# A change to a kernel

A Trainium2 kernel in raw Bass. Each change is traced through the code before it is run; then its result is given, and at the end why.

## The inputs

From the reference program:

~~~python
kernel_name = 'mk_gps_d2_gnn_r16_a4d18e'
~~~

The reference program's inputs, by name, type and shape:

~~~text
x: float32 [3125, 256]
src: int32 [50000]
dst: int32 [50000]
edge_attr_384: float32 [50000, 384]
L0_gnn_Wq: float32 [256, 256]
L0_gnn_bq: float32 [256]
L0_gnn_Wk: float32 [256, 256]
L0_gnn_bk: float32 [256]
L0_gnn_Wv: float32 [256, 256]
L0_gnn_bv: float32 [256]
L0_gnn_Wskip: float32 [256, 256]
L0_gnn_bskip: float32 [256]
L0_gnn_Wgate: float32 [1, 768]
L0_gnn_bgate: float32 [1]
L0_gnn_ln_w: float32 [256]
L0_gnn_ln_b: float32 [256]
L0_gnn_prelu_a: float32 []
L0_mix_Wqkv: float32 [256, 768]
L0_mix_Wproj: float32 [256, 256]
L0_mix_bproj: float32 [256]
L0_mix_ln_g: float32 [256]
L0_mix_ln_b: float32 [256]
L0_mix_Wg1: float32 [256, 64]
L0_mix_bg1: float32 [64]
L0_mix_Wg2: float32 [64, 256]
L0_mix_bg2: float32 [256]
L0_ffn_Wr: float32 [256, 8]
L0_ffn_br: float32 [8]
L0_ffn_W1: float32 [8, 256, 256]
L0_ffn_b1: float32 [8, 256]
L0_ffn_g1: float32 [8, 256]
L0_ffn_be1: float32 [8, 256]
L0_ffn_m1: float32 [8, 256]
L0_ffn_v1: float32 [8, 256]
L0_ffn_W2: float32 [8, 256, 256]
L0_ffn_b2: float32 [8, 256]
L0_ffn_g2: float32 [8, 256]
L0_ffn_be2: float32 [8, 256]
L0_ffn_m2: float32 [8, 256]
L0_ffn_v2: float32 [8, 256]
L0_ffn_Wo: float32 [8, 256, 256]
L0_ffn_bo: float32 [8, 256]
L1_gnn_W_edge: float32 [256, 384]
L1_gnn_b_edge: float32 [256]
L1_gnn_W_node: float32 [256, 256]
L1_gnn_b_node: float32 [256]
L1_gnn_base_weight: float32 [256, 256]
L1_gnn_spline_weight: float32 [256, 256, 7]
L1_gnn_spline_scaler: float32 [256, 256]
L1_mix_w_qkv: float32 [768, 256, 5]
L1_mix_bn_gamma: float32 [768]
L1_mix_bn_beta: float32 [768]
L1_mix_w_dw: float32 [768, 1, 5]
L1_mix_w_pw: float32 [768, 32, 1]
L1_mix_w_res: float32 [256, 512, 1]
L1_mix_b_res: float32 [256]
L1_ffn_W1: float32 [256, 1024]
L1_ffn_b1: float32 [1024]
L1_ffn_Wg: float32 [1024, 8]
L1_ffn_bg: float32 [8]
L1_ffn_Wd: float32 [8, 1024, 256]
L1_ffn_bd: float32 [8, 256]
~~~

## The kernel

This version passes the check below. Parts that the changes do not touch are left out, as marked.

~~~python
from contextlib import ExitStack
import numpy as np
import concourse.bass as bass
from concourse import mybir
from concourse.alu_op_type import AluOpType as ALU
F32 = mybir.dt.float32
I32 = mybir.dt.int32
BF16 = mybir.dt.bfloat16
ACT = mybir.ActivationFunctionType
AX = mybir.AxisListType
P = 128
N = 3125
NT = -(-N // P)
NP = NT * P
F = 256
FT = F // P
U = 5
TU = NT // U
CW = NP // 10
NC = NP // CW
E = 50000
G = 2
UN = 4
ROW_TILES = 4
ET = -(-E // P) + G
ET += -ET % ROW_TILES
EP = ET * P
# ... lines 28 to 32 left out
LINES = 64
# ... lines 34 to 39 stand in the diff
ED = 384
EC = ED // P
BIG = 1.0e30
LN_EPS = 1e-5
# ... lines 44 to 55 left out
        self.eng, self.sem, self.n, self.base = eng, sem, 0, 0
# ... lines 57 to 67 left out
        self.nc, self.name, self.ctx = nc, name, ExitStack()
# ... lines 69 to 72 left out
    def sb(self, name, shape, dt=F32):
        return self.ctx.enter_context(self.nc.sbuf_tensor(f"{self.name}_{name}", shape, dt))
    def gather_sem(self, name):
        return self.nc.alloc_semaphore(f"{self.name}_{name}")
    def sem(self, name):
        return self.ctx.enter_context(self.nc.semaphore(f"{self.name}_{name}"))
# ... lines 79 to 82 left out
        def _(sp):
            start = used[0]
            for i, n in enumerate(used):
                if i + 1 == len(used) or used[i + 1] != n + 1:
                    sp.sem_clear(range(start, n + 1))
                    start = used[i + 1] if i + 1 < len(used) else None
# ... lines 89 to 99 left out
def layer_norm(nc, name, src, rows, cols, ident, banks, spread=None):
# ... lines 101 to 105 left out
        transposed, copied, own = st.sem("transposed"), st.sem("copied"), st.sem("own")
# ... lines 107 to 127 left out
            def _(pe):
                for tt in range(TU):
                    for u in range(U):
                        pe.wait_ge(rows_ready, tt * U + u + 1)
                        pe.wait_ge(copied, (tt * U + u) * FT + FT)
                        for f in range(FT):
                            nc.tensor.transpose(banks[u][:, f * P:(f + 1) * P],
                                                rows[:, bass.ds(tt * U + u, 1), f * P:(f + 1) * P],
                                                ident[:]).then_inc(transposed, 1)
            @block.scalar
            def _(act):
                act.sem_inc(copied, U * FT)
                act.wait_ge(var_ready, 1)
                nc.scalar.activation(rstd[:], mv[:, :, 1], ACT.Sqrt).then_inc(std_ready, 1)
                with act.Fori(0, TU) as tt:
                    for u in range(U):
                        act.wait_ge(transposed, (tt * U + u) * FT + FT)
                        for f in range(FT):
                            to = cols[:, f, bass.ds((tt * U + u) * P, P)]
                            nc.scalar.activation(to, banks[u][:, f * P:(f + 1) * P], ACT.Copy).then_inc(copied, 1)
# ... lines 148 to 152 left out
        rows = st.sb("rows", [P, U, n, F])
        loaded, product, added = st.sem("loaded"), st.sem("product"), st.sem("added")
# ... lines 155 to 185 left out
            def _(dve):
                dve.sem_inc(added, U)
                with dve.Fori(0, TU) as tt:
                    for u in range(U):
                        dve.wait_ge(stored[u], (tt + 1) * (16 * n))
                        for j in range(n):
                            dve.wait_ge(product, (tt * U + u) * n + j + 1)
                            nc.vector.tensor_tensor(rows[:, u, j], bank(u * n + j), b[:, j], ALU.add).then_inc(added, 1)
def constants(nc, a, m, banks):
    R = ET // ROW_TILES
    ALL = ROW_TILES * NT
    PARTS = -(-STEPS // 512)
    with Stage(nc, "const") as st:
# ... lines 199 to 207 left out
        peak = st.sb("peak", [ALL, 2])
# ... lines 209 to 215 stand in the diff
        packed = m.xT[0:1].rearrange("p f n -> p (f n)")[:, 2 * LINE_WIDE:2 * LINE_WIDE + 1024].rearrange("p (k n) -> p k n", k=2)
        edges, nodes, filled, made = st.sem("edges"), st.sem("nodes"), st.sem("filled"), st.sem("made")
        ends_loaded, halved = st.sem("ends_loaded"), st.sem("halved")
        own, tables, turned, lines, used = (st.sem(x) for x in ("own", "tables", "turned", "lines", "used"))
        def part(j):
            return slice(j * 512, min(STEPS, (j + 1) * 512))
        with nc.Block() as block:
            @block.sync
            def _(sp):
                sp.dma_start(dst_i[:], a["dst_tiles"]).then_inc(edges, 16)
                for half in range(2):
                    sp.dma_start(lines_i[half * LINES:(half + 1) * LINES], a["dst_lines"]).then_inc(ends_loaded, 16)
                sp.dma_start(m.src[:], a["src_tiles"]).then_inc(nodes, 16)
                sp.dma_start(m.x[:], a["x"].rearrange("(t p) f -> p t f", p=P)).then_inc(nodes, 16)
                sp.wait_ge(nodes, 32)
# ... lines 231 to 262 left out
            def _(dve):
# ... lines 264 to 291 left out
                c(nc.vector.tensor_tensor_scan(ends, ones, count, 0.0, ALU.mult, ALU.add))
# ... lines 293 to 299 stand in the diff
                c(nc.vector.scalar_tensor_tensor(shift, tile_no[0:1], float(1 << PACK), shift, ALU.mult, ALU.add))
                c(nc.vector.tensor_copy(step, shift))
                c(nc.vector.tensor_tensor(step[:, 1:NT], shift[:, 1:NT], shift[:, 0:NT - 1], ALU.subtract))
# ... lines 303 to 309 stand in the diff
                    dve.wait_ge(lines, j + 1)
                    c(nc.vector.scalar_tensor_tensor(packed[:, j % 2, 0:w], number[0:1, part(j)], float(G),
# ... lines 312 to 341 left out
def step_at(eng, m, s):
    v = eng.value_load(m.steps[0:1, bass.ds(s, 1)])
    why = "the steps are made of tiles that exist"
    t = eng.snap(eng.bass.s_assert_within(v >> PACK, 0, NT - 1, skip_runtime_bounds_check_because=why))
    i = eng.snap(eng.bass.s_assert_within(v & ((1 << PACK) - 1), 0, ET - G, skip_runtime_bounds_check_because=why))
    return t, i
def word_at(eng, m, s):
    return eng.value_load(m.steps[0:1, bass.ds(s, 1)])
def node_tile(eng, v):
    return eng.snap(eng.bass.s_assert_within(v >> PACK, 0, NT - 1,
                                             skip_runtime_bounds_check_because="the steps are made of tiles that exist"))
def edge_tile(eng, v):
    return eng.snap(eng.bass.s_assert_within(v & ((1 << PACK) - 1), 0, ET - G,
# ... lines 355 to 364 stand in the diff
        ix = st.sb("ix", [P, RING * G], I32)
        in_x = NT * F // (G * 2 * F)
        qv_x = m.x[:].rearrange("p t f -> p (t f)")[:, 0:in_x * G * 2 * F].rearrange("p (u g f) -> p u g f", u=in_x, g=G)
        qv_more = st.sb("qv", [P, RING - in_x, G, 2 * F])
# ... lines 369 to 381 stand in the diff
            @block.sync
            def _(sp):
# ... lines 384 to 389 stand in the diff
                        t, i = step_at(sp, m, r * RING + u)
# ... lines 391 to 398 left out
                        sp.dma_start(m.d_v[u % UN][:, bass.ds(i, G), :], qv(u)[:, :, F:2 * F]).then_inc(stored[u], 16)
# ... lines 400 to 414 stand in the diff
                    for u in range(RING):
                        pool.wait_ge(index, r * RING + (u + 1))
# ... lines 417 to 424 left out
            def _(pe):
                pe.wait_ge(k_loaded, 16)
                def spread_out(r, u):
# ... lines 428 to 434 stand in the diff
                    t, i = step_at(pe, m, r * RING + u)
                    pe.wait_ge(hots, r * RING + (u + 1 + UN))
                    pe.wait_ge(freed, r * RING + (u + 1 + RING - UN))
                    for g in range(G):
# ... lines 439 to 465 stand in the diff
                    dve.wait_ge(k_made, r * RING + (u + 1))
                    nc.vector.tensor_scalar(hotT[:, u % UN], numbers(u), m.node[:, bass.ds(t, 1)], None, ALU.is_equal).then_inc(hots, 1)
                def score(r, u, more):
# ... lines 469 to 472 left out
                    nc.vector.tensor_tensor(qk[:, u % 2].rearrange("p (g f) -> p g f", g=G), qv(u)[:, :, 0:F],
                                            banks[u % UN][:, 0:G * F].rearrange("p (g f) -> p g f", g=G), ALU.mult).then_inc(freed, 1)
# ... lines 475 to 480 left out
                    nc.vector.tensor_reduce(dot[:, u % 2], qk[:, u % 2].rearrange("p (g h d) -> p g h d", g=G, h=HEADS),
                                            AX.X, ALU.add).then_inc(reduced, 1)
# ... lines 483 to 485 left out
                    at = m.scores[:, :, bass.ds(i, G)]
                    nc.vector.tensor_tensor(at, at, dot[:, u % 2].rearrange("p g h -> p h g"), ALU.add).then_inc(scored, 1)
                last = last_round(dve, m, RING)
                for u in range(2):
# ... lines 490 to 500 stand in the diff
    ROW = TR * P
    with Stage(nc, "largest") as st:
        dst = st.sb("dst", [R, 3, ROW], I32)
        S = st.sb("S", [R, HEADS, ROW])
        wide = st.sb("V", [P, HEADS, ROW])
        V = wide[0:R]
        W = st.sb("W", [R, HEADS, ROW])
# ... lines 508 to 515 left out
        loaded, own, rows, scans, turned, done, backs, kept = (
            st.sem(x) for x in ("loaded", "own", "rows", "scans", "turned", "done", "backs", "kept"))
        with nc.Block() as block:
            @block.sync
            def _(sp):
                for j, x in enumerate(("dst_scan", "before_scan", "after_scan")):
                    sp.dma_start(dst[:, j], a[x]).then_inc(loaded, 16)
                sp.wait_ge(loaded, 48)
# ... lines 524 to 545 left out
            def _(act):
                for b in range(TR):
                    act.wait_ge(backs, b + 1)
                    nc.scalar.activation(m.probs[:].rearrange("p (r b) h -> p b r h", b=TR)[:, b],
                                         banks[b][:, 0:HEADS * R].rearrange("p (h r) -> p r h", h=HEADS), ACT.Copy)
            @block.vector
            def _(dve):
# ... lines 553 to 568 left out
                for j, (seen, out) in enumerate(((S, V), (V, W))):
# ... lines 570 to 582 left out
                    dve.wait_ge(turned, 3 * j + 3)
# ... lines 584 to 588 left out
                dve.sem_inc(done, 1)
        unordered_scores(nc, a, m, st, S, wide)
def unordered_scores(nc, a, m, st, S, wide):
# ... lines 592 to 599 stand in the diff
    ix = st.sb("ix", [P, 1], I32)
    got = st.sb("got", [P, HEADS])
    named, kept, arrived, used, maxed, stored, own, indexed, taken, gathers = (
        st.sem(x) for x in ("named", "rows_kept", "arrived", "used", "maxed", "stored", "own2", "indexed", "taken", "gathers"))
    gathered = st.gather_sem("gathered")
    rows_begun = st.sem("rows_begun")
    with nc.Block() as block:
        @block.sync
        def _(sp):
            with sp.If(sp.value_load(m.unsorted[0:1, 0:1], min_val=0, max_val=1) > 0):
                sp.dma_start(m.d_rows, S[:].rearrange("r h e -> r (h e)")).then_inc(kept, 16)
# ... lines 611 to 617 stand in the diff
                sp.dma_start(m.d_best.rearrange("(t p) h -> p t h", p=P), best[:]).then_inc(stored, 16)
# ... lines 619 to 634 left out
        def _(dve):
            with dve.If(dve.value_load(m.unsorted[0:1, 0:1], min_val=0, max_val=1) > 0):
# ... lines 637 to 642 left out
                with dve.Fori(0, R) as r:
                    dve.wait_ge(arrived, r * 32 + 32)
                    nc.vector.tensor_copy(mask[:, 0], to[:]).then_inc(own, 1)
                    dve.wait_ge(own, r * (4 * NT + 1) + (start + 1))
                    dve.sem_inc(rows_begun, 1)
                    with dve.Fori(0, NT) as t:
                        done = r * (4 * NT + 1) + t * 4 + (start + 1)
# ... lines 650 to 656 stand in the diff
                        b = best[:, bass.ds(t, 1), :]
                        nc.vector.tensor_tensor(b, b, row_best[:].unsqueeze(1), ALU.max).then_inc(own, 1)
                        dve.wait_ge(own, done + 4)
# ... lines 660 to 662 left out
                with dve.Fori(0, ET) as j:
                    dve.wait_ge(gathered, j * 16 + 16)
                    nc.vector.tensor_copy(m.probs[:, bass.ds(j, 1), :], got[:].unsqueeze(1)).then_inc(taken, 1)
def attention_sums(nc, a, m, banks):
    WIDE = F + HEADS
    with Stage(nc, "attend") as st:
# ... lines 669 to 673 left out
        weighted, multiplied, kept, hots, copied, own = (
            st.sem(x) for x in ("weighted", "multiplied", "kept", "hots", "copied", "own"))
        diff, exps, free, x_loaded = st.sem("diff"), st.sem("exps"), st.sem("free"), st.sem("x_loaded")
        arrived = [st.sem(f"arrived{u}") for u in range(UN)]
        with nc.Block() as block:
# ... lines 679 to 691 stand in the diff
                act.wait_ge(diff, 3)
                nc.scalar.activation(m.probs[:], m.probs[:], ACT.Exp, scale=float(HD) ** -0.5).then_inc(exps, 1)
                def distance(word, u, g):
                    t, i = node_tile(act, word), edge_tile(act, word)
                    nc.scalar.activation(far[:, u, g * P:(g + 1) * P], m.node_no[:, bass.ds(t * P, P)], ACT.Abs,
                                         bias=minus[:, bass.ds(i + g, 1)]).then_inc(own, 1)
                def one_hot(r, u):
                    act.wait_ge(own, r * (UN * G) + (G * u + G))
                    act.wait_ge(multiplied, r * UN + (u + 1))
                    nc.scalar.activation(hot[:, u], far[:, u], ACT.Relu, scale=-1.0, bias=1.0).then_inc(hots, 1)
# ... lines 702 to 781 left out
            def _(pe):
                with pe.Fori(0, rounds_of(pe, m)) as r:
                    for u in range(UN):
                        s = pe.snap(r * UN + u)
                        pe.wait_ge(hots, s + (1 + UN))
                        pe.wait_ge(copied, s + 1)
                        pe.wait_ge(weighted, s + (1 + UN))
                        pe.wait_ge(kept, s + 1)
                        for g in range(G):
# ... lines 791 to 921 stand in the diff
    with Stage(nc, "mix") as st:
# ... lines 923 to 926 left out
        gate = st.sb("gate", [P, 2, CW])
        folded, wq_kept, gained, b1_made, own, own_pool = (
# ... lines 929 to 935 stand in the diff
                    nc.tensor.matmul(banks[7][:, 0:GH], m.mix_ln[:, 1, f:f + 1].to_broadcast([P, P]), m.wg1[:, f], start=f == 0, stop=f == FT - 1)
# ... lines 937 to 1038 left out
def node_layers(nc, a, m, banks):
# ... lines 1040 to 1044 left out
    with Stage(nc, "nodes") as st:
        W = st.sb("W", [P, XQ, 3, FT, F])
# ... lines 1047 to 1054 left out
        top = st.sb("top", [P, U])
        total = st.sb("total", [P, U])
# ... lines 1057 to 1073 left out
        loaded, own, std_bn, scales, x_biased, own_pool = (
            st.sem(x) for x in ("loaded", "own", "std_bn", "scales", "x_biased", "own_pool"))
        wload = [st.sem(f"wload{e}") for e in range(XQ)]
        hid, relu, outs, summed, begun = (st.sem(x) for x in ("hid", "relu", "outs", "summed", "begun"))
# ... lines 1078 to 1080 left out
        logits, zs, exps, w_ready, turned_w, kept_w, biased = (
            st.sem(x) for x in ("logits", "zs", "exps", "w_ready", "turned_w", "kept_w", "biased"))
# ... lines 1083 to 1116 left out
            def _(pool):
                for p in range(TU):
                    nc.gpsimd.tensor_tensor(m.x[:, tiles(p)], m.x[:, tiles(p)], bproj.unsqueeze(1).to_broadcast([P, U, F]), ALU.add).then_inc(x_biased, 1)
                for p in range(TU):
                    pool.wait_ge(var_a, p + 1)
                    nc.gpsimd.memset(m.sums[:, tiles(p)], 0.0)
# ... lines 1123 to 1377 left out
        ix = st.sb("ix", [P, UN * G], I32)
# ... lines 1379 to 1383 left out
        loaded, index, made, ready, multiplied, kept, biased = (
            st.sem(x) for x in ("w", "index", "made", "ready", "multiplied", "kept", "biased"))
# ... lines 1386 to 1392 left out
            def _(sp):
                sp.dma_start(w[:], a["gnn1_wedge"]).then_inc(loaded, 16)
                sp.dma_start(b[:], a["gnn1_bedge"]).then_inc(loaded, 16)
                with sp.Fori(0, rounds_of(sp, m)) as r:
                    for u in range(UN):
                        t, i = step_at(sp, m, r * UN + u)
                        sp.wait_ge(made, r * UN + (u + 1))
                        sp.sem_inc(free, 1)
                        sp.dma_start(eT[:, u], a["edges"][:, bass.ds(i, G)]).then_inc(arrived[u], 16)
            @block.scalar
            def _(act):
                with act.Fori(0, rounds_of(act, m)) as r:
                    for u in range(UN):
                        t, i = step_at(act, m, r * UN + u)
                        act.wait_ge(ready, r * UN + (u + 1))
                        nc.scalar.activation(ix[:, u * G:(u + 1) * G], m.src[:, bass.ds(i, G)], ACT.Copy).then_inc(index, 1)
# ... lines 1409 to 1466 left out
                def project(r, u):
                    pe.wait_ge(arrived[u], r * 16 + 16)
                    pe.wait_ge(biased, r * UN + u)
                    for g in range(G):
                        for c in range(EC):
                            mm = nc.tensor.matmul(banks[u][:, g * F:(g + 1) * F], eT[:, u, g, c], w[:, c], start=c == 0, stop=c == EC - 1)
                    mm.then_inc(made, 1)
# ... lines 1474 to 1497 left out
KS = 7
def spline_layer(nc, a, m, banks):
    SETS = 3
# ... lines 1501 to 1509 left out
        wide = st.sb("wide", [P, SETS, KS, FT * P])
        spl = st.sb("spl", [P, SETS, KS, FT * P])
        loaded, turned, copied, own, own_act, parts, bases, made, added, knots = (
            st.sem(x) for x in ("loaded", "turned", "copied", "own", "own_act", "parts", "bases", "made", "added", "knots"))
        with nc.Block() as block:
            @block.sync
            def _(sp):
                for to, x in ((wb, "base_w"), (ws, "spline_w"), (scaler, "spline_scaler")):
                    sp.dma_start(to[:], a[x]).then_inc(loaded, 16)
                sp.wait_ge(loaded, 48)
# ... lines 1520 to 1633 left out
        loaded, own, own_act = st.sem("loaded"), st.sem("own"), st.sem("own_act")
        (sq_done, root, lns, ln, scaled, turned, tcopied, h_made, h_kept, h_seen, var_in, var_out, tables) = (
            st.sem(x) for x in ("sq", "root", "lns", "ln", "scaled", "turned", "tcopied", "h_made", "h_kept", "h_seen",
                                "var_in", "var_out", "tables"))
# ... lines 1638 to 1646 left out
            def _(sp):
                for to, x in ((w[:], "ball_w"), (gb[:], "ball_bn"), (wdw[:], "ball_wdw"), (mix[:, :, 1], "ball_wpw"),
                              (wres[:], "ball_wres"), (bres[:], "ball_bres")):
                    sp.dma_start(to, a[x]).then_inc(loaded, 16)
                sp.wait_ge(loaded, 16 * 6)
# ... lines 1652 to 1888 left out
        before = st.sb("before", [P, P])
# ... lines 1890 to 1894 left out
        top = st.sb("top", [P, NT])
        total = st.sb("total", [P, NT])
# ... lines 1897 to 1908 left out
        rows = m.rows[:].rearrange("p t f -> p (t f)")
# ... lines 1910 to 1912 left out
        loaded, own, hid, gelu, logits, z_kept, turned_z, zs, exps, chosen, counted, placed, named, made = (
            st.sem(x) for x in ("loaded", "own", "hid", "gelu", "logits", "z_kept", "turned_z", "zs", "exps", "chosen", "counted",
                                "placed", "named", "made"))
        experts, turned, staged, x_stored = (st.sem(x) for x in ("experts", "turned", "staged", "x_stored"))
# ... lines 1917 to 2077 left out
        turned2, copied, y_made, done = (st.sem(x) for x in ("turned2", "copied", "y_made", "done"))
# ... lines 2079 to 2128 left out
            def _(act):
                for j in range(SLOTS):
                    for q in range(2):
                        act.wait_ge(turned2, 2 * j + q + 1)
                        if j >= U:
                            act.wait_ge(y_made, j - U + 1)
                        nc.scalar.activation(hS[:, j % U * HID + q * HALF:j % U * HID + (q + 1) * HALF], banks[j % 2 * 2 + q][:, 0:HALF],
                                             ACT.Copy).then_inc(copied, 1)
# ... lines 2137 to 2150 left out
def network(nc, a, out):
    ctx = ExitStack()
    with ctx:
        m = Memory()
        def sb(name, shape, dt=F32):
            return ctx.enter_context(nc.sbuf_tensor(name, shape, dt))
        m.psum = ctx.enter_context(nc.psum_tensor("bank", [P, 8 * 512], F32))
        banks = [m.psum[:, i * 512:(i + 1) * 512] for i in range(8)]
        m.out = out
        m.ident = sb("ident", [P, P])
        m.zeros = sb("zeros", [P, 512])
        m.x = sb("x", [P, NT, F])
        m.rows = sb("rows", [P, NT, F])
        m.xT = sb("xT", [P, FT, NP])
        edge_ctx = ctx.enter_context(ExitStack())
        m.sums = edge_ctx.enter_context(nc.sbuf_tensor("sums", [P, NT, F + HEADS], F32))
        step_ctx = edge_ctx.enter_context(ExitStack())
        area, m.node, m.src, m.dst, m.rounds, m.unsorted = (
            step_ctx.enter_context(nc.sbuf_tensor(name, shape, dt)) for name, shape, dt in (
# ... lines 2170 to 2173 left out
        m.node_no, m.steps = m.area[:, 0:NP], m.area[0:1, NP:NP + STEPS].bitcast(I32)
        m.wnode = m.area[:, 2 * U * F:2 * U * F + FT * F].rearrange("p (f n) -> p f n", f=FT)
        m.wskip, m.wproj = (m.area[:, NP + 3 * U * F + k * FT * F:NP + 3 * U * F + (k + 1) * FT * F].rearrange("p (f n) -> p f n", f=FT)
# ... lines 2177 to 2182 stand in the diff
        m.d_steps = nc.dram_tensor("steps_copy", (1, STEPS), I32, kind="Internal").ap()
# ... lines 2184 to 2190 left out
        with nc.sbuf_tensor("probs", [P, ET, HEADS], F32) as m.probs, nc.sbuf_tensor("scores", [P, HEADS, ET], F32) as m.scores:
# ... lines 2192 to 2194 left out
            largest_scores(nc, a, m, banks)
# ... lines 2196 to 2213 stand in the diff
        spline_layer(nc, a, m, banks)
        edge_ctx.close()
# ... lines 2216 to 2231 left out
    src = np.concatenate([f["src"], np.zeros(EP - E, np.int32)])
# ... lines 2233 to 2293 left out
~~~

## The check

Each version is built for the chip and then run in the instruction-level simulator with its race detector on. The run must end, and the outputs must be finite and agree with the reference within bounds. A version can fail by a data race, a semaphore race, a deadlock, NaN or inf, wrong values, a read of memory that it has not written, or a refusal by the build. The simulator fills memory that was never written with NaN and refuses most reads of bytes that still belong to an earlier tile.

## Change 1, to the kernel above

~~~diff
--- before.py
+++ after.py
@@ -34,6 +34,8 @@
 LINE_WIDE = (LINE + 1) * P
 assert LINES * LINE >= ET and LINES * 2 == P and NP < 1 << 16
 RING = 8
+FIRST, SHIFT, SECOND = 5, 3, NT // 2
+FEWEST = {UN: 2, RING: FIRST + SHIFT + SECOND + 2}
 STEPS = (NT * -(-ET // G) // RING + 2) * RING
 HEADS = 4
 HD = F // HEADS
@@ -209,7 +211,7 @@
         work = st.sb("work", [1, 8, NT])
         count_i = st.sb("count_i", [1, NT], I32)
         number = st.sb("number", [NT, STEPS])
-        begun = st.sb("begun", [NT, STEPS])
+        begun = m.rows[0:NT].rearrange("p t f -> p (t f)")[:, 0:STEPS]
         columns = st.sb("columns", [NT, 2])
         lines_i = m.xT[:].rearrange("p f n -> p (f n)")[:, 0:LINE_WIDE].bitcast(I32)
         lines_f = m.xT[:].rearrange("p f n -> p (f n)")[:, LINE_WIDE:2 * LINE_WIDE]
@@ -293,7 +295,7 @@
                 for k, many in enumerate((UN, RING)):
                     for j in range(2):
                         c(nc.vector.tensor_scalar(m.rounds[:, 2 * k + j:2 * k + j + 1], ends[:, NT - 1:NT],
-                                                  float(many - 1 - j * many), None, ALU.add))
+                                                  float(many - 1 - j * many), float((FEWEST[many] - j) * many), ALU.add, ALU.max))
                     c(nc.vector.tensor_scalar(m.rounds[:, 2 * k:2 * k + 2], m.rounds[:, 2 * k:2 * k + 2], many.bit_length() - 1, None, ALU.arith_shift_right))
                 c(nc.vector.tensor_tensor(begin, ends, count, ALU.subtract))
                 c(nc.vector.scalar_tensor_tensor(shift, begin, -float(G), first, ALU.mult, ALU.add))
@@ -303,7 +305,7 @@
                 dve.sem_inc(tables, 1)
                 dve.wait_ge(turned, 7)
                 c(nc.vector.tensor_copy(columns[:], banks[4][0:NT, 0:2]))
-                c(nc.vector.tensor_scalar(begun[:], number[:], columns[:, 0:1], None, ALU.is_ge))
+                c(nc.vector.tensor_scalar(begun, number[:], columns[:, 0:1], None, ALU.is_ge))
                 dve.sem_inc(tables, 1)
                 for j in range(PARTS):
                     w = min(STEPS, (j + 1) * 512) - j * 512
@@ -355,10 +357,10 @@
                                              skip_runtime_bounds_check_because="the steps are made of tiles that exist"))
 def last_round(eng, m, many=UN):
     at = 3 if many == RING else 1
-    return eng.value_load(m.rounds[0:1, at:at + 1], min_val=1, max_val=STEPS // many - 1)
+    return eng.value_load(m.rounds[0:1, at:at + 1], min_val=FEWEST[many] - 1, max_val=STEPS // many - 1)
 def rounds_of(eng, m, many=UN):
     at = 2 if many == RING else 0
-    return eng.value_load(m.rounds[0:1, at:at + 1], min_val=NT // many, max_val=STEPS // many)
+    return eng.value_load(m.rounds[0:1, at:at + 1], min_val=FEWEST[many], max_val=STEPS // many)
 def edge_scores(nc, a, m, banks):
     with Stage(nc, "scores") as st:
         k = st.sb("k", [P, NT, F])
@@ -369,13 +371,25 @@
         hotT = st.sb("hotT", [P, UN, G * P])
         qk = st.sb("qk", [P, 2, G * F])
         dot = st.sb("dot", [P, 2, G, HEADS])
+        wk, wv = (m.vec[:, 2 * k:2 * k + 2] for k in range(2))
+        x_tile = wk.rearrange("p f n -> p (f n)").rearrange("p (k f n) -> p k f n", k=2, f=FT)
+        ekv = m.vec[:, 4:8].rearrange("p (u k) f -> p u (k f)", u=2)
+        top = st.sb("top", [P, FT])
+        again = st.sb("again", [P, NT])
+        total = st.sb("total", [P, FT])
+        kT = m.rows[:].rearrange("p t f -> p (t f)").rearrange("p (f n) -> p f n", f=FT)
         freed, reduced, index, spread, hots, k_made, scored = (
             st.sem(x) for x in ("freed", "reduced", "index", "spread", "hots", "k_made", "scored"))
+        (w_loaded, product, kT_kept, shift, exps, own, spread_in, spread_root, front_made, ekv_kept, back_made) = (
+            st.sem(x) for x in ("w_loaded", "product", "kT_kept", "shift", "exps", "own", "spread_in", "spread_root",
+                                "front_made", "ekv_kept", "back_made"))
+        tiled = st.sem("tiled")
+        steps_saved = st.sem("steps_saved")
         k_loaded, gathers, seen = st.sem("k_loaded"), st.sem("gathers"), st.sem("seen")
         stored = [st.sem(f"stored{u}") for u in range(RING)]
         gathered = [st.gather_sem(f"gathered{g}") for g in range(RING * G)]
         def numbers(u):
-            return banks[UN + u % UN][:, 0:G * P]
+            return banks[UN + u % 2][:, 0:G * P]
         def qv(u):
             return qv_x[:, u] if u < in_x else qv_more[:, u - in_x]
         with nc.Block() as block:
@@ -384,6 +398,9 @@
                 for u in range(RING):
                     sp.sem_inc(stored[u], 16)
                 sp.dma_start(k[:], m.d_k.rearrange("(t p) f -> p t f", p=P)).then_inc(k_loaded, 16)
+                sp.dma_start(wk, a["mix_wk"]).then_inc(w_loaded, 16)
+                sp.dma_start(wv, a["mix_wv"]).then_inc(w_loaded, 16)
+                sp.dma_start(m.d_steps, m.steps).then_inc(steps_saved, 16)
                 rounds = rounds_of(sp, m, RING)
                 with sp.Fori(0, rounds) as r:
                     for u in range(RING):
@@ -400,15 +417,57 @@
                 for u in range(RING):
                     sp.wait_ge(stored[u], rounds * 16 + 16)
                     sp.sem_inc(seen, 1)
+                sp.wait_ge(steps_saved, 16)
             @block.scalar
             def _(act):
                 act.sem_inc(freed, RING)
-                with act.Fori(0, rounds_of(act, m, RING)) as r:
+                act.sem_inc(kT_kept, FT)
+                act.sem_inc(ekv_kept, 1)
+                def sources(r, u):
+                    s = act.snap(r * RING + u)
+                    t, i = step_at(act, m, s)
+                    act.wait_ge(freed, s + 1)
+                    nc.scalar.activation(ix[:, u * G:(u + 1) * G], m.src[:, bass.ds(i, G)], ACT.Copy).then_inc(index, 1)
+                def take_tile(t):
+                    act.wait_ge(front_made, t + 1)
+                    nc.scalar.activation(x_tile[:, 0], kT[:, :, bass.ds(t * P, P)], ACT.Copy).then_inc(tiled, 1)
+                    nc.scalar.activation(x_tile[:, 1], m.xT[:, :, bass.ds(t * P, P)], ACT.Copy).then_inc(tiled, 1)
+                def keep_front(t, u):
+                    act.wait_ge(front_made, t + 2)
+                    act.wait_ge(back_made, t + 1)
+                    nc.scalar.activation(ekv[:, u], banks[6][:], ACT.Copy).then_inc(ekv_kept, 1)
+                for u in range(RING):
+                    sources(0, u)
+                with act.Fori(0, FIRST) as n:
                     for u in range(RING):
-                        s = act.snap(r * RING + u)
-                        t, i = step_at(act, m, s)
-                        act.wait_ge(freed, s + 1)
-                        nc.scalar.activation(ix[:, u * G:(u + 1) * G], m.src[:, bass.ds(i, G)], ACT.Copy).then_inc(index, 1)
+                        sources(n + 1, u)
+                        if u % 2:
+                            j = u // 2
+                            act.wait_ge(product, n * 4 + (j + 1))
+                            nc.scalar.activation(kT[:, j % 2, bass.ds((n * 2 + j // 2) * CW, CW)], banks[6 + j % 2][:, 0:CW], ACT.Copy).then_inc(kT_kept, 1)
+                with act.Fori(FIRST + 1, FIRST + SHIFT) as r:
+                    for u in range(RING):
+                        sources(r, u)
+                for c in range(FT):
+                    act.wait_ge(shift, c + 1)
+                    nc.scalar.activation(kT[:, c, 0:N], kT[:, c, 0:N], ACT.Exp, bias=top[:, c:c + 1],
+                                         accum_out=total[:, c:c + 1]).then_inc(exps, 1)
+                for u in range(RING):
+                    sources(FIRST + SHIFT, u)
+                with act.Fori(0, SECOND) as n:
+                    for u in range(RING):
+                        sources(n + (FIRST + SHIFT + 1), u)
+                        if u in (0, 4):
+                            take_tile(n * 2 + u // 4)
+                        if u in (2, 6):
+                            keep_front(n * 2 + u // 4, u // 4)
+                with act.Fori(FIRST + SHIFT + SECOND + 1, rounds_of(act, m, RING)) as r:
+                    for u in range(RING):
+                        sources(r, u)
+                take_tile(NT - 1)
+                keep_front(NT - 1, 0)
+                act.wait_ge(spread_in, 1)
+                nc.scalar.activation(m.twice[:], m.twice[:], ACT.Sqrt).then_inc(spread_root, 1)
             @block.gpsimd
             def _(pool):
                 with pool.Fori(0, rounds_of(pool, m, RING)) as r:
@@ -428,7 +487,7 @@
                     t, i = step_at(pe, m, r * RING + u)
                     line = pe.snap(i >> LINE_BITS)
                     at = pe.snap((i & (LINE - 1)) * P)
-                    pe.wait_ge(hots, r * RING + (u + 1))
+                    pe.wait_ge(hots, r * RING + (u + 1 + UN - 2))
                     nc.tensor.matmul(numbers(u), m.pick[:, bass.ds(line, 1)].to_broadcast([P, P]),
                                      m.lines[:, bass.ds(at, G * P)], start=True, stop=True).then_inc(spread, 1)
                 def keys(r, u):
@@ -439,27 +498,77 @@
                         mm = nc.tensor.matmul(banks[u % UN][:, g * F:(g + 1) * F], hotT[:, u % UN, g * P:(g + 1) * P],
                                               k[:, bass.ds(t, 1), :].rearrange("p t f -> p (t f)"), start=True, stop=True)
                     mm.then_inc(k_made, 1)
+                def project(n, j):
+                    pe.wait_ge(w_loaded, 32)
+                    pe.wait_ge(kT_kept, n * 4 + (j + 1))
+                    for f in range(FT):
+                        mm = nc.tensor.matmul(banks[6 + j % 2][:, 0:CW], wk[:, f, j % 2 * P:(j % 2 + 1) * P],
+                                              m.xT[:, f, bass.ds((n * 2 + j // 2) * CW, CW)], start=f == 0, stop=f == FT - 1)
+                    mm.then_inc(product, 1)
+                def front(t):
+                    pe.wait_ge(tiled, 2 * t + 2)
+                    pe.wait_ge(ekv_kept, t + 1)
+                    for c in range(FT):
+                        nc.tensor.transpose(banks[6][:, c * P:(c + 1) * P], x_tile[:, 0, c], m.ident[:])
+                    for f in range(FT):
+                        mm = nc.tensor.matmul(banks[6][:, F:2 * F], x_tile[:, 1, f], wv[:, f], start=f == 0, stop=f == FT - 1)
+                    mm.then_inc(front_made, 1)
+                def back(t, u):
+                    pe.wait_ge(ekv_kept, t + 2)
+                    for c in range(FT):
+                        mm = nc.tensor.matmul(banks[7][:, c * P:(c + 1) * P], ekv[:, u, c * P:(c + 1) * P],
+                                              ekv[:, u, F + c * P:F + (c + 1) * P], start=False, stop=False)
+                    mm.then_inc(back_made, 1)
+                def step(r, u):
+                    if u + UN - 1 < RING:
+                        spread_out(r, u + UN - 1)
+                    else:
+                        spread_out(r + 1, u + UN - 1 - RING)
+                    keys(r, u)
                 last = last_round(pe, m, RING)
                 for u in range(UN - 1):
                     spread_out(0, u)
-                with pe.Fori(0, last) as r:
+                with pe.Fori(0, FIRST) as r:
                     for u in range(RING):
-                        if u + UN - 1 < RING:
-                            spread_out(r, u + UN - 1)
-                        else:
-                            spread_out(r + 1, u + UN - 1 - RING)
-                        keys(r, u)
+                        step(r, u)
+                        if u % 2:
+                            project(r, u // 2)
+                with pe.Fori(FIRST, FIRST + SHIFT) as r:
+                    for u in range(RING):
+                        step(r, u)
+                pe.wait_ge(kT_kept, 2 + 4 * FIRST)
+                nc.tensor.matmul(banks[7][:, 0:F], m.zeros[:, 0:P], m.zeros[:, 0:F], start=True, stop=False)
+                with pe.Fori(0, SECOND) as n:
+                    for u in range(RING):
+                        step(n + (FIRST + SHIFT), u)
+                        if u in (1, 5):
+                            front(n * 2 + u // 4)
+                        if u in (4, 7):
+                            back(n * 2 + u // 4, u // 4)
+                with pe.Fori(FIRST + SHIFT + SECOND, last) as r:
+                    for u in range(RING):
+                        step(r, u)
+                front(NT - 1)
                 for u in range(RING):
                     if u + UN - 1 < RING:
                         spread_out(last, u + UN - 1)
                     keys(last, u)
+                back(NT - 1, 0)
+                nc.tensor.matmul(banks[7][:, 0:F], m.zeros[:, 0:P], m.zeros[:, 0:F], start=False, stop=True).then_inc(back_made, 1)
             @block.vector
             def _(dve):
                 dve.sem_inc(hots, UN)
                 dve.sem_inc(k_made, UN)
                 dve.sem_inc(reduced, 2)
                 dve.sem_inc(scored, 1)
+                dve.sem_inc(back_made, 2)
+                dve.sem_inc(front_made, 1)
                 nc.vector.memset(m.scores[:], 0.0).then_inc(scored, 1)
+                c_ = Chain(dve, own)
+                c_(nc.vector.memset(m.context[:], 0.0))
+                c_(nc.vector.reciprocal(again[:], m.twice[:]))
+                c_(nc.vector.scalar_tensor_tensor(m.twice[:], m.twice[:], -LN_EPS, again[:], ALU.add, ALU.mult))
+                nc.vector.tensor_scalar(m.twice[:], m.twice[:], LN_EPS, None, ALU.add).then_inc(spread_in, 1)
                 def one_hot(r, u):
                     t, i = step_at(dve, m, r * RING + u)
                     dve.wait_ge(spread, r * RING + (u + 1))
@@ -490,11 +599,27 @@
                     t, i = step_at(dve, m, u)
                     dve.wait_ge(spread, u + 1)
                     nc.vector.tensor_scalar(hotT[:, u % UN], numbers(u), m.node[:, bass.ds(t, 1)], None, ALU.is_equal).then_inc(hots, 1)
-                with dve.Fori(0, last) as r:
+                with dve.Fori(0, FIRST + 1) as r:
+                    for u in range(RING):
+                        score(r, u, True)
+                dve.wait_ge(kT_kept, 2 + 4 * FIRST)
+                for c in range(FT):
+                    nc.vector.tensor_reduce(top[:, c:c + 1], kT[:, c, 0:N], AX.X, ALU.max, negate=True).then_inc(shift, 1)
+                with dve.Fori(FIRST + 1, last) as r:
                     for u in range(RING):
                         score(r, u, True)
                 for u in range(RING):
                     score(last, u, False)
+                B = HD // 2
+                dve.wait_ge(exps, FT)
+                c_(nc.vector.reciprocal(total[:], total[:]))
+                dve.wait_ge(spread_root, 1)
+                c_(nc.vector.reciprocal(m.twice[:], m.twice[:]))
+                dve.wait_ge(back_made, 2 + NT + 1)
+                for c in range(FT):
+                    for b in range(P // B):
+                        at = slice(b * B, (b + 1) * B)
+                        nc.vector.tensor_scalar(m.context[at, c, at], banks[7][at, c * P + b * B:c * P + (b + 1) * B], total[at, c:c + 1], None, ALU.mult)
 def largest_scores(nc, a, m, banks):
     TR = ROW_TILES
     R = ET // TR
@@ -592,8 +717,8 @@
     R, _, ROW = S.shape
     node_of = st.sb("node_of", [P, NT])
     to = st.sb("to", [P, ROW], I32)
-    mask = st.sb("mask", [P, 2, ROW])
-    row = st.sb("row", [P, HEADS, ROW])
+    mask = m.x[:].rearrange("p t f -> p (t f)")[:, 0:2 * ROW].rearrange("p (k n) -> p k n", k=2)
+    row = m.x[:].rearrange("p t f -> p (t f)")[:, 2 * ROW:(2 + HEADS) * ROW].rearrange("p (h n) -> p h n", h=HEADS)
     best = st.sb("best", [P, NT, HEADS])
     row_best = st.sb("row_best", [P, HEADS])
     index = st.sb("index", [P, ET], I32)
@@ -611,7 +736,7 @@
                 sp.wait_ge(kept, 16)
                 with sp.Fori(0, R) as r:
                     sp.wait_ge(used, r + 1)
-                    sp.dma_start(row[:].rearrange("p h e -> p (h e)"),
+                    sp.dma_start(row.rearrange("p h e -> p (h e)"),
                                  m.d_rows[bass.ds(r, 1), :].to_broadcast([P, HEADS * ROW])).then_inc(arrived, 16)
                     sp.dma_start(to[:], a["dst_scan"][bass.ds(r, 1), :].to_broadcast([P, ROW])).then_inc(arrived, 16)
                 sp.wait_ge(maxed, 1)
@@ -650,7 +775,7 @@
                         nc.vector.tensor_scalar(mask[:, 1], mask[:, 0], node_of[:, bass.ds(t, 1)], -BIG,
                                                 ALU.not_equal, ALU.mult).then_inc(own, 1)
                         dve.wait_ge(own, done + 1)
-                        nc.vector.tensor_tensor(wide[:], row[:], mask[:, 1].unsqueeze(1).to_broadcast([P, HEADS, ROW]), ALU.add).then_inc(own, 1)
+                        nc.vector.tensor_tensor(wide[:], row, mask[:, 1].unsqueeze(1).to_broadcast([P, HEADS, ROW]), ALU.add).then_inc(own, 1)
                         dve.wait_ge(own, done + 2)
                         nc.vector.tensor_reduce(row_best[:], wide[:], AX.X, ALU.max).then_inc(own, 1)
                         dve.wait_ge(own, done + 3)
@@ -679,13 +804,21 @@
             @block.sync
             def _(sp):
                 sp.dma_start(m.x[:], a["x"].rearrange("(t p) f -> p t f", p=P)).then_inc(x_loaded, 16)
+                for to, x in ((m.wqT, "mix_wqT"), (m.wg1, "mix_wg1"), (m.wg2, "mix_wg2"), (m.bg1, "mix_bg1"), (m.bg2, "mix_bg2"), (m.mix_ln, "mix_ln")):
+                    sp.dma_start(to[:], a[x]).then_inc(x_loaded, 16)
+                for j, x in enumerate(("gnn_bskip", "gnn_ln_w", "gnn_ln_b", "mix_bproj")):
+                    sp.dma_start(m.vec[:, j], a[x]).then_inc(x_loaded, 16)
+                sp.dma_start(m.vec[:, 4:7], a["gnn_wgate"]).then_inc(x_loaded, 16)
+                sp.dma_start(m.vec[:, 7], a["gnn1_bnode"]).then_inc(x_loaded, 16)
+                sp.dma_start(m.bgate[:], a["gnn_bgate"]).then_inc(x_loaded, 16)
+                sp.dma_start(m.slope[:], a["gnn_slope"]).then_inc(x_loaded, 16)
                 with sp.Fori(0, rounds_of(sp, m)) as r:
                     for u in range(UN):
                         t, i = step_at(sp, m, r * UN + u)
                         sp.wait_ge(weighted, r * UN + (u + 1))
                         sp.sem_inc(free, 1)
                         sp.dma_start(v[:, u], m.d_v[u][:, bass.ds(i, G), :]).then_inc(arrived[u], 16)
-                sp.wait_ge(x_loaded, 16)
+                sp.wait_ge(x_loaded, 16 * 15)
             @block.scalar
             def _(act):
                 act.sem_inc(multiplied, UN)
@@ -791,131 +924,6 @@
                             mm = nc.tensor.matmul(banks[u][:, 0:WIDE], hot[:, u, g * P:(g + 1) * P], pv[:, u, g],
                                                   start=g == 0, stop=g == G - 1)
                         mm.then_inc(multiplied, 1)
-def linear_attention(nc, a, m, banks):
-    B = 32
-    with Stage(nc, "context") as st:
-        wk = st.sb("wk", [P, FT, F])
-        wv = st.sb("wv", [P, FT, F])
-        ek = st.sb("ek", [P, 2, F])
-        v = st.sb("v", [P, 2, F])
-        top = st.sb("top", [P, FT])
-        again = st.sb("again", [P, NT])
-        total = st.sb("total", [P, FT])
-        kT = m.rows[:].rearrange("p t f -> p (t f)").rearrange("p (f n) -> p f n", f=FT)
-        loaded, product, copied, shift, exps, own = (st.sem(x) for x in ("loaded", "product", "copied", "shift", "exps", "own"))
-        saved, later, spread_in, spread_out = (st.sem(x) for x in ("saved", "later", "spread_in", "spread_out"))
-        turned, v_made, ek_copied, v_copied, done = (st.sem(x) for x in ("turned", "v_made", "ek_copied", "v_copied", "done"))
-        with nc.Block() as block:
-            @block.sync
-            def _(sp):
-                sp.dma_start(wk[:], a["mix_wk"]).then_inc(loaded, 16)
-                sp.dma_start(wv[:], a["mix_wv"]).then_inc(loaded, 16)
-                sp.dma_start(m.d_steps, m.steps).then_inc(saved, 16)
-                for to, x in ((m.wqT, "mix_wqT"), (m.wg1, "mix_wg1"), (m.wg2, "mix_wg2"), (m.bg1, "mix_bg1"), (m.bg2, "mix_bg2"), (m.mix_ln, "mix_ln")):
-                    sp.dma_start(to[:], a[x]).then_inc(later, 16)
-                for j, x in enumerate(("gnn_bskip", "gnn_ln_w", "gnn_ln_b", "mix_bproj")):
-                    sp.dma_start(m.vec[:, j], a[x]).then_inc(later, 16)
-                sp.dma_start(m.vec[:, 4:7], a["gnn_wgate"]).then_inc(later, 16)
-                sp.dma_start(m.vec[:, 7], a["gnn1_bnode"]).then_inc(later, 16)
-                sp.dma_start(m.bgate[:], a["gnn_bgate"]).then_inc(later, 16)
-                sp.dma_start(m.slope[:], a["gnn_slope"]).then_inc(later, 16)
-                sp.wait_ge(saved, 16)
-                for to, x in ((m.wskip, "gnn_wskip"), (m.wproj, "mix_wproj"), (m.wnode, "gnn1_wnode")):
-                    sp.dma_start(to, a[x]).then_inc(later, 16)
-                sp.wait_ge(loaded, 32)
-                sp.wait_ge(later, 16 * 17)
-            @block.tensor
-            def _(pe):
-                pe.wait_ge(loaded, 32)
-                with pe.Fori(0, NC) as i:
-                    for c in range(FT):
-                        pe.wait_ge(copied, i * FT + c + 1)
-                        for f in range(FT):
-                            mm = nc.tensor.matmul(banks[c][:, 0:CW], wk[:, f, c * P:(c + 1) * P],
-                                                  m.xT[:, f, bass.ds(i * CW, CW)], start=f == 0, stop=f == FT - 1)
-                        mm.then_inc(product, 1)
-                pe.wait_ge(exps, FT)
-                for c in range(FT):
-                    nc.tensor.matmul(banks[6 + c][:, 0:P], m.zeros[:, 0:P], m.zeros[:, 0:P], start=True, stop=False)
-                def front(t, u):
-                    pe.wait_ge(ek_copied, t + 1)
-                    for c in range(FT):
-                        tr = nc.tensor.transpose(banks[u][:, c * P:(c + 1) * P], kT[:, c, bass.ds(t * P, P)], m.ident[:])
-                    tr.then_inc(turned, 1)
-                    pe.wait_ge(v_copied, t + 1)
-                    for f in range(FT):
-                        mm = nc.tensor.matmul(banks[2 + u][:, 0:F], m.xT[:, f, bass.ds(t * P, P)], wv[:, f],
-                                              start=f == 0, stop=f == FT - 1)
-                    mm.then_inc(v_made, 1)
-                def back(t, u):
-                    pe.wait_ge(ek_copied, t + 3)
-                    pe.wait_ge(v_copied, t + 3)
-                    for c in range(FT):
-                        mm = nc.tensor.matmul(banks[6 + c][:, 0:P], ek[:, u, c * P:(c + 1) * P], v[:, u, c * P:(c + 1) * P],
-                                              start=False, stop=False)
-                    mm.then_inc(done, 1)
-                front(0, 0)
-                for tt in range(NT // 2):
-                    front(tt * 2 + 1, 1)
-                    back(tt * 2, 0)
-                    front(tt * 2 + 2, 0)
-                    back(tt * 2 + 1, 1)
-                back(NT - 1, 0)
-                for c in range(FT):
-                    nc.tensor.matmul(banks[6 + c][:, 0:P], m.zeros[:, 0:P], m.zeros[:, 0:P], start=False, stop=True).then_inc(done, 1)
-            @block.scalar
-            def _(act):
-                act.sem_inc(copied, FT)
-                act.wait_ge(spread_in, 1)
-                nc.scalar.activation(m.twice[:], m.twice[:], ACT.Sqrt).then_inc(spread_out, 1)
-                with act.Fori(0, NC) as i:
-                    for c in range(FT):
-                        act.wait_ge(product, i * FT + c + 1)
-                        nc.scalar.activation(kT[:, c, bass.ds(i * CW, CW)], banks[c][:, 0:CW], ACT.Copy).then_inc(copied, 1)
-                act.wait_ge(shift, FT)
-                for c in range(FT):
-                    nc.scalar.activation(kT[:, c, 0:N], kT[:, c, 0:N], ACT.Exp, bias=top[:, c:c + 1],
-                                         accum_out=total[:, c:c + 1]).then_inc(exps, 1)
-                act.sem_inc(ek_copied, 2)
-                with act.Fori(0, NT // 2) as half:
-                    t = half * 2
-                    for u in range(2):
-                        act.wait_ge(turned, t + u + 1)
-                        act.wait_ge(done, t + u + 1)
-                        nc.scalar.activation(ek[:, u], banks[u][:, 0:F], ACT.Copy).then_inc(ek_copied, 1)
-                act.wait_ge(turned, NT)
-                act.wait_ge(done, NT)
-                nc.scalar.activation(ek[:, 0], banks[0][:, 0:F], ACT.Copy).then_inc(ek_copied, 1)
-            @block.vector
-            def _(dve):
-                c_ = Chain(dve, own)
-                dve.sem_inc(v_copied, 2)
-                dve.sem_inc(done, 2)
-                c_(nc.vector.memset(m.context[:], 0.0))
-                c_(nc.vector.reciprocal(again[:], m.twice[:]))
-                c_(nc.vector.scalar_tensor_tensor(m.twice[:], m.twice[:], -LN_EPS, again[:], ALU.add, ALU.mult))
-                nc.vector.tensor_scalar(m.twice[:], m.twice[:], LN_EPS, None, ALU.add).then_inc(spread_in, 1)
-                dve.wait_ge(copied, FT * NC + FT)
-                for c in range(FT):
-                    nc.vector.tensor_reduce(top[:, c:c + 1], kT[:, c, 0:N], AX.X, ALU.max, negate=True).then_inc(shift, 1)
-                with dve.Fori(0, NT // 2) as half:
-                    t = half * 2
-                    for u in range(2):
-                        dve.wait_ge(v_made, t + u + 1)
-                        dve.wait_ge(done, t + u + 1)
-                        nc.vector.tensor_copy(v[:, u], banks[2 + u][:, 0:F]).then_inc(v_copied, 1)
-                dve.wait_ge(v_made, NT)
-                dve.wait_ge(done, NT)
-                nc.vector.tensor_copy(v[:, 0], banks[2][:, 0:F]).then_inc(v_copied, 1)
-                dve.wait_ge(exps, FT)
-                c_(nc.vector.reciprocal(total[:], total[:]))
-                dve.wait_ge(spread_out, 1)
-                c_(nc.vector.reciprocal(m.twice[:], m.twice[:]))
-                dve.wait_ge(done, 2 + NT + FT)
-                for c in range(FT):
-                    for b in range(P // B):
-                        at = slice(b * B, (b + 1) * B)
-                        nc.vector.tensor_scalar(m.context[at, c, at], banks[6 + c][at, at], total[at, c:c + 1], None, ALU.mult)
 def gated_mix(nc, a, m, banks):
     GH = F // 4
     CH = U * P
@@ -929,7 +937,13 @@
             st.sem(x) for x in ("folded", "wq_kept", "gained", "b1_made", "own", "own_pool"))
         hidden, scaled, gelu, turned, hT_kept, gated, sig, made, mixed = (
             st.sem(x) for x in ("hidden", "scaled", "gelu", "turned", "hT_kept", "gated", "sig", "made", "mixed"))
+        later = st.sem("later")
         with nc.Block() as block:
+            @block.sync
+            def _(sp):
+                for to, x in ((m.wskip, "gnn_wskip"), (m.wproj, "mix_wproj"), (m.wnode, "gnn1_wnode")):
+                    sp.dma_start(to, a[x]).then_inc(later, 16)
+                sp.wait_ge(later, 16 * 3)
             @block.tensor
             def _(pe):
                 for f in range(FT):
@@ -2177,6 +2191,15 @@
                             for k in range(2))
         m.mixed = m.rows[:].rearrange("p t f -> p (t f)").rearrange("p (c f n) -> p c f n", c=TU, f=FT)
         m.twice = step_ctx.enter_context(nc.sbuf_tensor("twice", [P, NT], F32))
+        GH = F // 4
+        vec_ctx = ctx.enter_context(ExitStack())
+        m.vec, m.bgate, m.slope = (vec_ctx.enter_context(nc.sbuf_tensor(name, shape, F32)) for name, shape in (
+            ("vec", [P, 8, F]), ("bgate", [P, 1]), ("slope", [P, 1])))
+        mix_ctx = ctx.enter_context(ExitStack())
+        m.wqT, m.wg1, m.wg2, m.bg1, m.bg2, m.mix_ln, m.context = (
+            mix_ctx.enter_context(nc.sbuf_tensor(name, shape, F32)) for name, shape in (
+                ("wqT", [P, FT, F]), ("wg1", [P, FT, GH]), ("wg2", [GH, F]), ("bg1", [P, GH]), ("bg2", [P, FT]),
+                ("mix_ln", [P, 2, FT]), ("context", [P, FT, P])))
         line_ctx = ctx.enter_context(ExitStack())
         m.pick = line_ctx.enter_context(nc.sbuf_tensor("pick", [P, LINES], BF16))
         m.lines = line_ctx.enter_context(nc.sbuf_tensor("lines", [P, LINE_WIDE], BF16))
@@ -2196,18 +2219,10 @@
             attention_sums(nc, a, m, banks)
         line_ctx.close()
         recycle_semaphores(nc)
-        GH = F // 4
-        with ExitStack() as vec_ctx:
-            m.vec, m.bgate, m.slope = (vec_ctx.enter_context(nc.sbuf_tensor(name, shape, F32)) for name, shape in (
-                ("vec", [P, 8, F]), ("bgate", [P, 1]), ("slope", [P, 1])))
-            with ExitStack() as mix_ctx:
-                m.wqT, m.wg1, m.wg2, m.bg1, m.bg2, m.mix_ln, m.context = (
-                    mix_ctx.enter_context(nc.sbuf_tensor(name, shape, F32)) for name, shape in (
-                        ("wqT", [P, FT, F]), ("wg1", [P, FT, GH]), ("wg2", [GH, F]), ("bg1", [P, GH]), ("bg2", [P, FT]),
-                        ("mix_ln", [P, 2, FT]), ("context", [P, FT, P])))
-                linear_attention(nc, a, m, banks)
-                gated_mix(nc, a, m, banks)
-            node_layers(nc, a, m, banks)
+        gated_mix(nc, a, m, banks)
+        mix_ctx.close()
+        node_layers(nc, a, m, banks)
+        vec_ctx.close()
         recycle_semaphores(nc)
         edge_convolution(nc, a, m, banks)
         step_ctx.close()
~~~

### Trace

1. Hunks in order.
 - Constants FIRST=5, SHIFT=3, SECOND=NT//2, and FEWEST.
 - `begun` moves from its own buffer onto `m.rows[0:NT]`.
 - `m.rounds` gets a floor through ALU.max, and the bounds in `last_round`/`rounds_of` change.
 - edge_scores: `wk`, `wv`, `x_tile` and `ekv` are carved from `m.vec`, `kT` from `m.rows`; eleven semaphores plus `tiled` and `steps_saved` are added; `numbers` shrinks to banks 4 and 5; banks 6 and 7 now serve the linear attention.
 - SP gets weight loads and the steps store.
 - ACT gets `sources`, `take_tile`, `keep_front`.
 - PE gets `project`, `front`, `back`, `step`.
 - DVE gets the shift, the reciprocals and the context writes.
 - unordered_scores: `mask` and `row` move onto `m.x`.
 - attention_sums: 14 weight loads are added and the wait becomes 16*15.
 - linear_attention is deleted.
 - gated_mix gets three loads.
 - network hoists `vec_ctx` and `mix_ctx`.

2. Constants. N=3125 gives NT=25, NP=3200, CW=320, NC=10. ET is 391+2=393, raised to 396. STEPS=(25*198//8+2)*8=(618+2)*8=4960. SECOND=12, FEWEST[RING]=5+3+12+2=22. For `begun`, 4960 of the 6400 columns of `m.rows` are used on 25 partitions, which fits. Whether another engine uses `m.rows` in that stage stands in left-out lines.

3. Rounds floor. j=0: max(ends+7, 176)>>3 is at least 22. j=1: max(ends-1, 168)>>3 is at least 21. So `last` = rounds-1 in every case, and the PE loop `Fori(20, last)` has at least one trip. The bounds match.

4. Numbers banks. Can spread_out(s) overwrite a bank still being read? It writes bank 4+s%2, last read by one_hot(s-2). `hots` starts at 4, so one_hot(s-2) brings it to s+3. The wait is `s + (1+UN-2)` = s+3. Closed. Prologue: s=0 needs 3, s=1 needs 4, s=2 needs 5, given by one_hot(0), which needs only spread 1. It moves.

5. Project. Copy number k=4n+j; the wait `kT_kept >= k+1` with 2 initial means copy k-2 has left bank 6+j%2. ACT copies after `product >= k+1`. The last trip, n=4 and j=3, has k=19, and `kT_kept` ends at 22, the value DVE and PE wait for. Column chunks n*2+j//2 run 0 to 9. ACT reaches copy (n,j) after sources(n+1,u), needing score(n,u), which needs keys(n,u); PE issues that before project(n,j). No cycle.

6. Exp, then take_tile(0) on ACT. Does anything order the in-place exp before the read of `kT`? `front_made >= 1` is met by DVE's initial increment, so it does not help. sources(8,0) comes after the exps on ACT, whose queue the Trainium skill calls strict FIFO; its `index` increment leads to gather(8,0), score(8,0), `freed`, and sources(9,0) waits for that before take_tile(0). The path goes through the other engines. Closed, given that a later ACT completion implies the earlier ones.

7. x_tile over wk. The last read of `wk` is project(4,3); ACT waited for `product` 20 before its last copy, ahead of take_tile. Closed.

8. front and keep_front. front(t) waits `tiled >= 2t+2` and `ekv_kept >= t+1`, with 1 initial, so keep_front(t-1) is done. keep_front(t) waits `front_made >= t+2` (1 initial plus t+1 fronts) and `back_made >= t+1` (2 initial, so back(t-2)). ACT calls `keep_front(n * 2 + u // 4, u // 4)` at u=2 and 6: slots 0 and 1. PE calls `front(n * 2 + u // 4)` at u=1 and 5: t=2n and 2n+1. These pair correctly.

9. back. Which tile does each call name? PE: `if u in (4, 7): back(n * 2 + u // 4, u // 4)`. At u=4, 4//4=1; at u=7, 7//4=1. Both calls are back(2n+1, 1); back(2n, 0) is never issued inside the loop. Question: can back(1, 1) at n=0, u=4 be served?
 - It waits `ekv_kept >= t+2` = 3.
 - `ekv_kept` starts at 1; keep_front(0) makes it 2.
 - The third comes from keep_front(1), which waits `front_made >= 3`.
 - `front_made` is 1 initial plus front(0), so 2; the third comes from front(1).
 - front(1) is issued by PE at u=5, after the call at u=4 in the same instruction stream.
 PE's wait thus stands in front of the only instruction that can lead to its release. No other line increments `ekv_kept` or `front_made`: DVE's `sem_inc(front_made, 1)` and ACT's `sem_inc(ekv_kept, 1)` are already counted. This is a cycle.

10. Do the others stop too? PE is stuck after step(8,4), so no keys beyond (8,4). DVE stalls at score(8,5) on `k_made`; ACT stalls in sources(9,5) on `freed`, or later at keep_front(1); the pool and SP starve. The first trip of the SECOND loop is reached on every run because rounds are at least 22.

11. Remaining places. unordered_scores: 6*512=3072 columns of `m.x`, reloaded by attend after that stage. attend: 1+6+4+1+1+1+1=15 DMAs, matching 16*15. gated_mix: `later` 16*3 for three loads; they write `m.area` slices, and the store of `m.steps` was waited for in edge_scores. Contexts close in the order line, mix, vec, step, a proper stack. The SBUF total cannot be formed from the lines printed.

12. Weighing. The earlier phases (rounds 0 to 7) close on their counts. The crossed wait of step 9 is certain on every schedule, before any output is written: PE waits for `ekv_kept` 3 while front(1) sits behind it. The forecast is a hang in edge_scores, in round 8, found by the run stopping.

Verdict before the run: it deadlocks (chance of passing: 2 in 100).

### Result

The version deadlocked.

~~~text
DeadlockException: Deadlock detected!
simulate(): machine quiescent with 13 timeline(s) still parked — deadlock:
  Core 0: ACT waits for DVE, DVE waits for PE, PE waits for ACT.
  The program has branches, so an instruction said to be still to come may never run.
  Core 0: ACT is stuck at I-2192 (RegisterAlu, just before kernel.py:430): scores_freed (Sem125) is 77 and must be >= 78. DVE I-4887 (TensorTensor, kernel.py:582) adds 1 on each pass of its loop, and DVE is stuck in that loop at I-5100; 15 more instructions would add to it.
  Core 0: DVE is stuck at I-5100 (EventSemaphore, just before kernel.py:582): scores_k_made (Sem130) is 73 and must be >= 74. PE I-3455 (Matmult, kernel.py:498) adds 1 on each pass of its loop, and PE is stuck in that loop at I-3653; 23 more instructions would add to it.
  Core 0: PE is stuck at I-3653 (Matmult, kernel.py:519): scores_ekv_kept (Sem141) is 2 and must be >= 3. ACT I-2132 (Activation, kernel.py:438) adds 1 on each pass of its loop, and ACT is stuck in that loop at I-2192; 2 more instructions would add to it.
  Core 0: PL is stuck at I-2492 (EventSemaphore, just before kernel.py:479): scores_index (Sem127) is 77 and must be >= 78. ACT I-2076 (Activation, kernel.py:430) adds 1 on each pass of its loop, and ACT is stuck in that loop at I-2192; 15 more instructions would add to it.
  Core 0: SP is stuck at I-1450 (EventSemaphore, just after kernel.py:345): scores_gath
~~~

## Trying a fix

Step 9 found it. PE's `scores_ekv_kept` 2 against 3 is back(1, 1) called at u=4 ahead of front(1). DVE's `scores_k_made` 73 against 74 lacks keys(8,5), and ACT's `scores_freed` 77 against 78 lacks score(8,5). The message is cut in SP's line.

~~~diff
--- before.py
+++ after.py
@@ -544,5 +544,5 @@
                         if u in (1, 5):
                             front(n * 2 + u // 4)
-                        if u in (4, 7):
+                        if u in (3, 7):
                             back(n * 2 + u // 4, u // 4)
                 with pe.Fori(FIRST + SHIFT + SECOND, last) as r:
~~~

At u=3 the call becomes back(2n, 0), which waits for `ekv_kept` 2n+2. keep_front(2n) gives that after front(2n) at u=1 and score(n+8,2), whose keys PE issued at u=2. back(2n+1, 1) stays at u=7. The total stays 24 looped calls, so 2+NT+1 is reached. The remaining risk is a fault past this point: the indirect order from exp to take_tile, or left-out uses of the reused buffers. Chance of passing: 88 in 100.

The patched version passed the check.

The pass confirms that the wait was the fault and that no later one stops the simulated run; the patched version was not run on a chip. The patch cures the fault: all 25 tiles enter the sum once. It keeps the whole change: the first call of each trip moves from u=4 to u=3 and so names `back(2n, 0)`, where at u=4 the expression named `back(2n+1, 1)`, the same call as at u=7.

## Why change 1 failed

The rule comes from the code: one instruction stream must not wait for an increment that only its own later instruction can lead to. Before the change the deleted `linear_attention` named its tiles outright, `back(tt * 2, 0)` and `back(tt * 2 + 1, 1)`, each after the front of its own tile. A chip would hang likewise (not run); the Trainium skill's page on debugging hangs names unsatisfiable semaphore waits as a usual cause.

The trace in hindsight. The forecast was right, by the true cause. Step 9 decided it, and the message confirms its counts. The second place that step 10 leaves open for ACT is false: keep_front(1) stands at u=6, behind sources(9,5), which needs the score(8,5) that DVE cannot reach. The run shows ACT at sources(9,5). The run settles that steps 4 to 7 let rounds 0 to 7 through. Step 3 recounts: max(ends+7, 176)>>3 >= 22 and max(ends-1, 168)>>3 >= 21. Step 2's other users of `m.rows` and step 11's SBUF total rested on left-out lines; the patched version was built and passed, which settles that the buffers fit, and settles the other users for the simulated run only.

To carry over. When an unrolled software pipeline derives a tile index from the unroll position, evaluate the expression at every position listed, then check that each wait's last increment does not depend on an instruction queued behind that wait on the same engine.
